# A change to a kernel

A Trainium2 kernel in raw Bass. Each change is traced through the code before it is run; then its result is given, and at the end why.

## The inputs

From the reference program:

~~~python
kernel_name = 'mk_xattn_ffn_d1_seqx_r4_1576ee'
_drawn_inputs = setup_inputs
def setup_inputs(seed: int=0):
    np.random.seed(seed)
    _w = jnp.asarray
    def _rec_inputs():
        import jax
        import jax.numpy as jnp
        _rk = jax.random.key(seed)
        x = 7.22e-05 + 1 * jax.random.normal(jax.random.fold_in(_rk, 1), (32, 128, 512), jnp.float32)
        _lenS = 128 - jax.random.randint(jax.random.fold_in(_rk, 7), (32,), 0, max(1, 128 // 4) + 1, jnp.int32)
        _lenS2 = 128 - jax.random.randint(jax.random.fold_in(_rk, 8), (32,), 0, max(1, 128 // 4) + 1, jnp.int32)
        _ctx_2048P = jax.random.normal(jax.random.fold_in(_rk, 11), (32, 16, 512), jnp.float32)
        _ctx_2048c = jax.random.dirichlet(jax.random.fold_in(_rk, 511), 0.3 * jnp.ones((16,), jnp.float32), (32, 128))
        _ctx_2048t = jnp.einsum('bsk,bkd->bsd', _ctx_2048c, _ctx_2048P)
        _ctx_2048t = _ctx_2048t * jax.lax.rsqrt(jnp.mean(jnp.square(_ctx_2048t)) + 1e-12) * 0.953939
        ctx_2048 = 4.13588e-05 + 0.999923 * (_ctx_2048t + 0.3 * jax.random.normal(jax.random.fold_in(_rk, 611), (32, 128, 512), jnp.float32))
        return (x, ctx_2048)
    x, ctx_2048 = _rec_inputs()
    def _L0_xattn_setup():
        import jax, jax.numpy as jnp
        import numpy as np
        N_HEAD = 8
        key = jax.random.key(seed)
        k1, k2, k3 = jax.random.split(key, 3)
        b, d, m = (4, 256, 512)
        c, n = (256, 512)
        q = jax.random.normal(k1, (b, d, m), dtype=jnp.float32)
        k = jax.random.normal(k2, (d // d * b, d, n), dtype=jnp.float32).reshape(b, d, n)
        v = jax.random.normal(k3, (b, c, n), dtype=jnp.float32)
        return {'q': q, 'k': k, 'v': v}
    _L0_xattn_all = _L0_xattn_setup()
    _L0_xattn_in = {k: v for k, v in _L0_xattn_all.items() if k in ()}
    del _L0_xattn_all
    def _L0_ffn_setup():
        import jax, jax.numpy as jnp
        import numpy as np
        DIM = 512
        HIDDEN = 2048
        NUM_EXPERTS = 2
        BATCH, SEQ = (4, 256)
        key = jax.random.key(seed)
        k1, k2, k3, k4 = jax.random.split(key, 4)
        x = jax.random.normal(k1, (BATCH, SEQ, DIM), dtype=jnp.float32)
        w_router = jax.random.normal(k2, (NUM_EXPERTS, DIM), dtype=jnp.float32) * (1.0 / np.sqrt(DIM))
        w_fc = jax.random.normal(k3, (NUM_EXPERTS, HIDDEN, DIM), dtype=jnp.float32) * (1.0 / np.sqrt(DIM))
        w_proj = jax.random.normal(k4, (NUM_EXPERTS, DIM, HIDDEN), dtype=jnp.float32) * (1.0 / np.sqrt(HIDDEN))
        return {'x': x, 'w_router': w_router, 'w_fc': w_fc, 'w_proj': w_proj}
    _L0_ffn_all = _L0_ffn_setup()
    _L0_ffn_in = {k: v for k, v in _L0_ffn_all.items() if k in ('w_router', 'w_fc', 'w_proj')}
    del _L0_ffn_all
    return {'x': x, 'ctx_2048': ctx_2048, 'L0_ffn_w_router': _L0_ffn_in['w_router'], 'L0_ffn_w_fc': _L0_ffn_in['w_fc'], 'L0_ffn_w_proj': _L0_ffn_in['w_proj']}
def setup_inputs(seed=0):
    import zlib
    import numpy as np
    out = dict(_drawn_inputs(seed))
    spreads = {}
    factors = {}
    for name, (base, spread) in spreads.items():
        noise = np.random.default_rng([zlib.crc32(name.encode()), seed]).standard_normal(out[name].shape)
        drawn = base * np.exp(spread * noise) if base else spread * noise
        out[name] = jnp.asarray(drawn.astype(out[name].dtype))
    for name, factor in factors.items():
        out[name] = (out[name] * factor).astype(out[name].dtype)
    return out
~~~

## The kernel

This version passes the check below. Parts that the changes do not touch are left out, as marked.

~~~python
from contextlib import ExitStack
import concourse.bass as bass
from concourse import mybir
ALU = mybir.AluOpType
ACT = mybir.ActivationFunctionType
AX = mybir.AxisListType
F32 = mybir.dt.float32
BF16 = mybir.dt.bfloat16
I32 = mybir.dt.int32
F32R = mybir.dt.float32r
P = 128
def wait(eng, sem, value):
    if not isinstance(value, int) or value > 0:
        eng.wait_ge(sem, value)
def build_program(nc, x, ctx, w_router, w_fc, w_proj, out):
    NB, D, M = x.shape
    H = 8
    DH = D // H
    NCH = M // P
    GH = 4
    NG = H // GH
    NQ = NG * NCH
    NE, HID, _ = w_fc.shape
    NTOK = NB * D
    CAP = NTOK + P
    NT = CAP // P
    KC = M // P
    HH = HID // 2
    HS = HH // 512
    HC = HH // P
    HI, LO = 0, 1
    ROW = M + 4
    LEAD = 4
    SPLIT = 6
    KR = SPLIT * DH
    EPS = 1e-5
    SCALE = 1.0 / float(DH) ** 0.5
    RING = 3
    K_PART = [0, 1, 0, 1, 2, 0]
    Q_PART = [0, 0, 1, 1, 0, 2]
    assert D == P and M == 512 and NQ == H and NB == NE * HID // P
    sorted_rows = nc.dram_tensor("sorted_rows", (CAP, ROW), F32, kind="Internal").ap()
    partial = nc.dram_tensor("partial", (CAP, M), F32, kind="Internal").ap()
    up_t = nc.dram_tensor("up_t", (2, P, NE, 2, KC, HH), F32, kind="Internal").ap()
    down_t = nc.dram_tensor("down_t", (2, P, NE, 2, HC, M), F32, kind="Internal").ap()
# ... lines 46 to 49 left out
    def wfc_block(n):
        return wfc_rows[(n // 8) % 2 * (HID // P) + n // 16 * HC + n % 8]
    def wpr_block(n):
        return wpr_rows[n // 4, :, bass.ds((n % 4) * 512, 512)]
    with ExitStack() as outer:
        def sem(name):
            return outer.enter_context(nc.semaphore(name))
        def psum(name, shape):
            return outer.enter_context(nc.psum_tensor(name, shape, F32))
        def keep(name, shape, dt):
            return outer.enter_context(nc.sbuf_tensor(name, shape, dt))
# ... lines 61 to 67 left out
        expert_of = keep("expert_of", [1, NT], I32)
        up_sb = keep("up_sb", [P, NE, 2, KC, HH], F32R)
        inner = ExitStack()
        def sb(name, shape, dt):
            return inner.enter_context(nc.sbuf_tensor(name, shape, dt))
        kst = sb("kst", [P, RING, H, M], BF16)
# ... lines 74 to 110 left out
        slot = sb("slot", [P, 1], I32)
# ... lines 112 to 115 left out
        starts = sb("starts", [1, NT], F32)
        wst = [sb("wst0", [P, 512], F32), sb("wst1", [P, 512], F32)]
        w_raw = [sb("w_raw0", [P, NCH, P], F32), sb("w_raw1", [P, NCH, P], F32)]
        w_hi = [sb("w_hi0", [P, NCH, P], F32R), sb("w_hi1", [P, NCH, P], F32R)]
        w_lo = [sb("w_lo0", [P, NCH, P], F32R), sb("w_lo1", [P, NCH, P], F32R)]
        inner.close()
        second = outer.enter_context(ExitStack())
        def sb2(name, shape, dt):
            return second.enter_context(nc.sbuf_tensor(name, shape, dt))
        down_sb = sb2("down_sb", [P, NE, 2, HC, M], F32R)
        part_in = sb2("part_in", [P, 3, M], F32)
        rows_in = sb2("rows_in", [P, 3, ROW], F32)
        f_ln = sb2("f_ln", [P, M], F32)
        f_lnt = sb2("f_lnt", [P, 2, KC, P], F32R)
        half_h = sb2("half_h", [P, 2, 512], F32)
        leaky = sb2("leaky", [P, 2, 512], F32)
        act = sb2("act", [P, 2, 512], F32)
        act_t = sb2("act_t", [P, 2, HC, P], F32R)
        absd = sb2("absd", [P, 1], F32)
# ... lines 135 to 141 left out
        at_bank, y_bank = a_bank[0:2], o_bank
# ... lines 143 to 146 left out
        v_const = sem("v_const")
# ... lines 148 to 163 left out
            sem(n) for n in ("ldiff_done", "one_done", "front_done", "back_done"))
        slot_done, count_done, token_done, row_done, scattered = (
            sem(n) for n in ("slot_done", "count_done", "token_done", "row_done", "scattered"))
        pad_a, pad_done, table_a, table_done, padded = (
            sem(n) for n in ("pad_a", "pad_done", "table_a", "table_done", "padded"))
        w_rounded = [sem("w_rounded0"), sem("w_rounded1")]
        w_split = [sem("w_split0"), sem("w_split1")]
        w_stored = [sem("w_stored0"), sem("w_stored1")]
        up_loaded = [sem("up_loaded0"), sem("up_loaded1")]
        down_loaded = [sem("down_loaded0"), sem("down_loaded1")]
        rows_loaded, part_loaded, part_stored = sem("rows_loaded"), sem("part_loaded"), sem("part_stored")
        f_hi_done, a_hi_done = sem("f_hi_done"), sem("a_hi_done")
        f_ln_done, f_t, f_t_moved = sem("f_ln_done"), sem("f_t"), sem("f_t_moved")
        h_done, half_done, leaky_done, act_done, a_t, a_t_moved = (
            sem(n) for n in ("h_done", "half_done", "leaky_done", "act_done", "a_t", "a_t_moved"))
        negd_done, absd_done, expd_done, den_done, top_done = (
            sem(n) for n in ("negd_done", "absd_done", "expd_done", "den_done", "top_done"))
        y_psum, y_done, y_stored = sem("y_psum"), sem("y_done"), sem("y_stored")
        y_summed, count_init, passed = sem("y_summed"), sem("count_init"), sem("passed")
        scalar_left, vector_left = sem("scalar_left"), sem("vector_left")
        def has(b):
            return not isinstance(b, int) or 0 <= b < NB
        def iterations(eng, emit):
            for it in range(-3, 2):
                emit(it)
            with eng.Fori(2, NB - 4) as it:
                emit(it)
            for it in range(NB - 4, NB + 1):
                emit(it)
        def tiles(eng, emit, after_first=None):
            for p in range(2):
                emit(p * NT)
                if after_first:
                    after_first(p)
                with eng.Fori(p * NT + 1, (p + 1) * NT - p) as n:
                    emit(n)
            emit(2 * NT - 1, more=False)
        def score_head(it, s):
            return (it + 1, s + LEAD) if s < H - LEAD else (it + 2, s + LEAD - H)
        MORE = NCH
        V_ORDER = [(s, j) for s in range(NQ) for j in range(NCH + (s in (0, 2, 4, 6)))]
        A_ORDER = [(s, j) for s in range(NQ) for j in range(GH + (s in (1, 3, 5, 6)))]
        def quad(it, s):
            return (it, s + 1) if s < NQ - 1 else (it + 1, 0)
        def v_exists(it, s, j):
            return has(score_head(it, s)[0]) if j < MORE else has(it + {0: -1, 2: -1, 4: 1, 6: 0}[s])
        def a_exists(it, s, j):
            return has(quad(it, s)[0]) if j < MORE else has(it + {1: 0, 3: 0, 5: 3, 6: -1}[s])
        def filled(order, exists, it, place):
            if not isinstance(it, int):
                return it * len(order) + (filled(order, exists, 2, place) - 2 * len(order))
            return sum(exists(t, *entry) for t in range(-3, NB + 1) for n, entry in enumerate(order)
                       if (t - it) * len(order) + n < place)
        def v_through(it, s, j):
            return filled(V_ORDER, v_exists, it, V_ORDER.index((s, j)) + 1)
        def a_through(it, s, j):
            return filled(A_ORDER, a_exists, it, A_ORDER.index((s, j)) + 1)
        def v_slot(it, s, j):
            n = V_ORDER.index((s, j))
            return v_bank[n % len(v_bank)], filled(V_ORDER, v_exists, it, n - len(v_bank) + 1)
        def a_slot(it, s, j):
            n = A_ORDER.index((s, j))
            return a_bank[n % len(a_bank)], filled(A_ORDER, a_exists, it, n - len(a_bank) + 1)
        def settled(eng):
            eng.sem_inc(passed, 1)
        block = outer.enter_context(nc.Block())
        @block.sync
        def _(sp):
            sp.dma_start(weighted[:, :], w_router[0].partition_broadcast(P)).then_inc(wr_loaded, 16)
            sp.dma_start(wdiff[:, :], w_router[1].partition_broadcast(P)).then_inc(wr_loaded, 16)
            def load_inputs(b):
                wait(sp, krest_done, b)
                wait(sp, k1_done, b)
                if not isinstance(b, int) or b > 0:
                    sp.wait_ge(a_read, a_through(b - 4, 5, MORE))
                sp.dma_start(c_in[:, :], ctx_dh[b]).then_inc(c_loaded, 16)
                wait(sp, q_done, b)
                sp.dma_start(x_in[:, :], x_dh[b]).then_inc(x_loaded, 16)
# ... lines 242 to 244 left out
            def step(it):
                if has(it + 2):
# ... lines 247 to 251 left out
                    for n, part in enumerate(K_PART):
# ... lines 253 to 256 left out
                        sp.dma_start(kst[n * DH:(n + 1) * DH, b % RING, :, :],
                                     kparts[:, part, :]).then_inc(k_stacked, 16)
                if has(it - 1):
                    if not isinstance(it, int) or it > 1:
                        sp.wait_ge(v_read, v_through(it - 1, 2, MORE))
                    sp.dma_start(x_res[:, :], x[it - 1]).then_inc(res_loaded, 16)
                if has(it + 2):
# ... lines 264 to 267 left out
                    for n, part in enumerate(Q_PART):
                        sp.dma_start(qst[n * DH:(n + 1) * DH, b % RING, :, :],
                                     qparts[:, part, :]).then_inc(q_stacked, 16)
                if has(it):
                    store_weights(it, 0)
# ... lines 273 to 282 left out
            def store_weights(it, w):
                if w == 0:
                    def dst(part):
                        return up_t[it // 16, :, (it // 8) % 2, part, :, bass.ds(it % 8 * P, P)]
                else:
                    def dst(part):
                        return down_t[(it % 4) // 2, :, it // 16, part, bass.ds((it % 2) * 4, 4),
                                      bass.ds((it // 4) % 4 * P, P)]
                sp.wait_ge(w_split[w], it + 1)
                settled(sp)
                sp.dma_start(dst(HI), w_hi[w][:, :, :].bitcast(F32)).then_inc(w_stored[w], 16)
                sp.dma_start(dst(LO), w_lo[w][:, :, :].bitcast(F32)).then_inc(w_stored[w], 16)
                if has(it + 1):
                    block_of = (wfc_block, wpr_block)[w]
                    sp.dma_start(wst[w][:, :], block_of(it + 1)).then_inc(wst_loaded[w], 16)
            iterations(sp, step)
            def load_up(p):
                for e in range(NE):
                    for part in (HI, LO):
                        sp.dma_start(up_sb[:, e, part, :, :].bitcast(F32), up_t[p, :, e, part, :, :]).then_inc(up_loaded[e], 16)
            def load_down(p):
                for e in range(NE):
                    for part in (HI, LO):
                        sp.dma_start(down_sb[:, e, part, :, :].bitcast(F32),
                                     down_t[p, :, e, part, :, :]).then_inc(down_loaded[e], 16)
            sp.wait_ge(w_stored[0], 32 * NB)
            load_up(0)
            sp.wait_ge(scalar_left, 1)
            sp.wait_ge(vector_left, 1)
            sp.wait_ge(scattered, 16 * NB)
            sp.wait_ge(padded, 16)
            def load_rows(n):
                if not isinstance(n, int) or n >= 3:
                    sp.wait_ge(y_done, n - 2)
                    settled(sp)
                wait(sp, rows_loaded, 16 * n)
                if not isinstance(n, int):
                    settled(sp)
                sp.dma_start(rows_in[:, n % 3, :],
                             sorted_rows[bass.ds(n % NT * P, P), :]).then_inc(rows_loaded, 16)
            def store_part(n):
                sp.wait_ge(y_done, n + 1)
                settled(sp)
                sp.dma_start(partial[bass.ds(n * P, P), :], y_out[:, :]).then_inc(part_stored, 16)
            def load_part(n):
                sp.wait_ge(part_loaded, 16 * (n - NT)) if not isinstance(n, int) or n > NT else None
                if not isinstance(n, int):
                    settled(sp)
                sp.dma_start(part_in[:, n % 3, :],
                             partial[bass.ds((n - NT) * P, P), :]).then_inc(part_loaded, 16)
            load_rows(0)
            sp.wait_ge(w_stored[1], 32 * NB)
            load_down(0)
            load_rows(1)
            load_rows(2)
            with sp.Fori(3, NT + 2) as n:
                load_rows(n)
                store_part(n - 3)
            sp.wait_ge(h_done, HS * NT)
            load_up(1)
            sp.wait_ge(y_psum, HS * NT)
            load_down(1)
            store_part(NT - 1)
            sp.wait_ge(part_stored, 16 * NT)
            load_part(NT)
            load_part(NT + 1)
            with sp.Fori(NT + 2, 2 * NT) as n:
                load_rows(n)
                load_part(n)
        @block.gpsimd
        def _(pool):
# ... lines 354 to 365 left out
            def power(dst, var, tmp, have, mid, done, b):
                pool.wait_ge(have, b + 1)
                settled(pool)
                pool.tensor_scalar(tmp[:, :], var, EPS, None, ALU.add).then_inc(mid, 1)
                pool.wait_ge(mid, b + 1)
                pool.tensor_tensor(dst, tmp[:, :], neghalf[:, :], ALU.pow).then_inc(done, 1)
            def values(it, b, g):
                wait(pool, pv_done, NQ * (b - 1) + NCH * (g + 1))
                pool.wait_ge(a_read, a_through(it - 1, 5, MORE))
                pool.tensor_copy(vt[:, g * GH:(g + 1) * GH, :, 0:DH],
                                 vt_next[:, b % RING, g * GH:(g + 1) * GH, :, :]).then_inc(v_half[g], 1)
            def split_weights(it, w):
                pool.wait_ge(w_rounded[w], it + 1)
                wait(pool, w_stored[w], 32 * it)
                pool.tensor_tensor(w_lo[w][:, :, :], w_raw[w][:, :, :], w_hi[w][:, :, :].bitcast(F32),
                                   ALU.subtract).then_inc(w_split[w], 1)
            def place(it, b):
                pool.wait_ge(a_read, a_through(it, 6, MORE))
                wait(pool, scattered, 16 * b)
                settled(pool)
                pool.tensor_tensor(ahead[:, :], ranks[:, 0:1], count1[:, :], ALU.add).then_inc(front_done, 1)
                pool.tensor_scalar(back[:, :], token[:, :], -float(CAP - 1), None, ALU.add).then_inc(back_done, 1)
                pool.wait_ge(front_done, 2 * b + 1)
                settled(pool)
# ... lines 390 to 401 left out
                settled(pool)
                pool.tensor_copy(slot[:, :], slot_f[:, :]).then_inc(slot_done, 1)
                pool.tensor_scalar(token[:, :], token[:, :], float(P), None, ALU.add).then_inc(token_done, 1)
                pool.tensor_tensor(count1[:, :], count1[:, :], ranks[:, 1:2], ALU.add).then_inc(count_done, 1)
# ... lines 406 to 459 left out
        def _(sc):
            def exps(it, s):
                b, q = quad(it, s)
                if not has(b):
                    return
                for hh in range(GH):
                    sc.wait_ge(a_filled, a_through(it, s, hh))
                    if hh == 0:
                        wait(sc, pv_done, b * NQ + q - 3)
                    nc.scalar.activation(probs[:, q % 4, hh, :], a_slot(it, s, hh)[0][:, :], ACT.Exp,
                                         scale=SCALE).then_inc(a_read, 1)
# ... lines 471 to 508 left out
            def take_weights(it, s):
                w = s // 2
                sc.wait_ge(a_filled, a_through(it, s, MORE))
                wait(sc, w_split[w], it)
                nc.scalar.activation(w_raw[w][:, :, :],
                                     a_slot(it, s, MORE)[0][:, :].rearrange("p (k n) -> p k n", k=NCH),
                                     ACT.Copy).then_inc(a_read, 1)
            def round_weights(it, s):
                w = s // 2
                sc.wait_ge(a_read, a_through(it, s, MORE))
                wait(sc, w_stored[w], 32 * it)
                nc.scalar.activation(w_hi[w][:, :, :], w_raw[w][:, :, :], ACT.Copy).then_inc(w_rounded[w], 1)
            def o_evac(b, g):
                sc.wait_ge(pv_done, NQ * b + NCH * (g + 1))
                if not isinstance(b, int) or b > 0:
                    sc.wait_ge(v_filled, v_through(b, 0, MORE) if g else v_through(b - 1, 6, MORE))
                nc.scalar.activation(o_sb[:, g, :], o_bank[:, :], ACT.Copy).then_inc(o_moved[g], 1)
            iterations(sc, step)
            nc.scalar.activation(left_mark[:, :], neghalf[:, :], ACT.Copy).then_inc(scalar_left, 1)
            sc.wait_ge(vector_left, 1)
            def round_rows(n):
                sc.wait_ge(f_t, n + 1)
                wait(sc, h_done, HS * n)
                nc.scalar.activation(f_lnt[:, HI, :, :], xt_bank[:, :].rearrange("p (k n) -> p k n", k=KC),
                                     ACT.Copy).then_inc(f_hi_done, 1)
            def tile(n, more=True):
                sc.wait_ge(absd_done, n + 1)
                wait(sc, den_done, n)
                nc.scalar.activation(expd[:, :], absd[:, :], ACT.Exp, scale=-1.0).then_inc(expd_done, 1)
                def turned(hs):
                    m = n * HS + hs
                    sc.wait_ge(a_t, m + 1)
                    wait(sc, y_psum, m - 1)
                    nc.scalar.activation(act_t[:, HI, 4 * hs:4 * hs + 4, :],
                                         at_bank[hs % 2][:, :].rearrange("p (k n) -> p k n", k=4),
                                         ACT.Copy).then_inc(a_hi_done, 1)
                def slice_(hs):
                    m = n * HS + hs
                    sc.wait_ge(h_done, m + 1)
                    nc.scalar.activation(half_h[:, hs % 2, :], h_bank[hs % 2][:, :], ACT.Copy,
                                         scale=0.5).then_inc(half_done, 1)
                    sc.wait_ge(leaky_done, m + 1)
                    wait(sc, a_t, m - 1)
                    nc.scalar.activation(act[:, hs % 2, :], leaky[:, hs % 2, :], ACT.Square).then_inc(act_done, 1)
                slice_(0)
                turned(0)
                slice_(1)
                if more:
                    round_rows(n + 1)
                turned(1)
            round_rows(0)
            tiles(sc, tile)
        @block.tensor
        def _(pe):
            pe.wait_ge(const_ready, 6)
            pe.wait_ge(v_const, 2)
            def transposed(src, dst, done):
                for k in range(NCH):
                    last = nc.tensor.transpose(dst[:, k * P:(k + 1) * P], src[:, k * P:(k + 1) * P], ident[:, :])
                last.then_inc(done, 1)
            def score(it, s, j):
                b, h = score_head(it, s)
                if h == 0 and j == 0:
                    pe.wait_ge(k_stacked, 16 * SPLIT * (b + 1))
                    pe.wait_ge(q_stacked, 16 * SPLIT * (b + 1))
                bank, before = v_slot(it, s, j)
                wait(pe, v_read, before)
                nc.tensor.matmul(bank[:, :], qst[0:KR, b % RING, h, j * P:(j + 1) * P],
                                 kst[0:KR, b % RING, h, :], start=True, stop=True).then_inc(v_filled, 1)
            def shift(it, s, hh):
                b, q = quad(it, s)
                h, c = (q // NCH) * GH + hh, q % NCH
                if q == 0 and hh == 0:
                    pe.wait_ge(c_stacked, 32 * (b + 1))
                bank, before = a_slot(it, s, hh)
                wait(pe, a_read, before)
                nc.tensor.matmul(bank[:, :], kst[0:KR + 2, b % RING, h, c * P:(c + 1) * P],
                                 qst[0:KR + 2, b % RING, h, :], start=True, stop=True).then_inc(a_filled, 1)
            def product(b, q):
                g, c = q // NCH, q % NCH
                pe.wait_ge(a_read, a_through(b, q - 1, GH - 1) if q else a_through(b - 1, NQ - 1, GH - 1))
                if c == 0:
                    pe.wait_ge(v_half[g], b + 1)
                    if g == 0:
# ... lines 593 to 595 left out
                for hh in range(GH):
                    last = nc.tensor.matmul(o_bank[32 * hh:32 * hh + 32, :], vt[:, g * GH + hh, c, :],
                                            probs[:, q % 4, hh, :], start=(c == 0), stop=(c == NCH - 1))
                last.then_inc(pv_done, 1)
            def more_for_scalar(it, s):
                if (s, MORE) not in A_ORDER or not a_exists(it, s, MORE):
                    return
                bank, before = a_slot(it, s, MORE)
                if s == 1 or s == 3:
                    pe.wait_ge(wst_loaded[s // 2], 16 * (it + 1))
                    wait(pe, a_read, before)
                    transposed(wst[s // 2], bank, a_filled)
                if s == 5:
                    pe.wait_ge(c_loaded, 16 * (it + 4))
                    wait(pe, a_read, before)
                    transposed(c_in, bank, a_filled)
                if s == 6:
                    pe.wait_ge(one_done, it)
                    wait(pe, a_read, before)
                    nc.tensor.matmul(bank[:, 0:1], upper[:, :], to_one[:, :], start=True, stop=True)
                    nc.tensor.matmul(bank[:, 1:2], ones[:, :], to_one[:, :], start=True,
                                     stop=True).then_inc(a_filled, 1)
            def more_for_vector(it, s):
                if (s, MORE) not in V_ORDER or not v_exists(it, s, MORE):
                    return
                bank, before = v_slot(it, s, MORE)
                wait(pe, v_read, before)
                if s == 0:
                    pe.wait_ge(o_moved[1], it)
                    transposed(o_sb[:, 1, :], bank, v_filled)
                if s == 2:
                    pe.wait_ge(v_read, v_through(it, 0, MORE))
                    for k in range(NCH):
                        last = nc.tensor.transpose(bank[:, k * P:(k + 1) * P], o_norm[:, k, :], ident[:, :])
                    last.then_inc(v_filled, 1)
                if s == 4:
                    pe.wait_ge(v_read, v_through(it, 3, NCH - 1))
                    pe.wait_ge(head_copied, it + 2)
                    nc.tensor.transpose(bank[0:H * NCH, 0:P], maxes[:, :], ident[:, :]).then_inc(v_filled, 1)
                if s == 6:
                    pe.wait_ge(o_moved[0], it + 1)
                    transposed(o_sb[:, 0, :], bank, v_filled)
            def step(it):
                for s in range(NQ):
                    for j in range(NCH):
                        if a_exists(it, s, j):
                            shift(it, s, j)
                        if v_exists(it, s, j):
                            score(it, s, j)
                    more_for_scalar(it, s)
                    if has(it):
                        product(it, s)
                    more_for_vector(it, s)
            iterations(pe, step)
            pe.wait_ge(scalar_left, 1)
            pe.wait_ge(vector_left, 1)
            pe.wait_ge(table_done, 1)
            def flip(n):
                pe.wait_ge(f_ln_done, n + 1)
                wait(pe, f_t_moved, n)
                transposed(f_ln, xt_bank, f_t)
            PRODUCTS = ((HI, HI), (LO, HI), (HI, LO))
            def tile(n, more=True):
                expert = pe.value_load(expert_of[0:1, bass.ds(n % NT, 1)], min_val=0, max_val=NE - 1)
                def up(hs):
                    m = n * HS + hs
                    wait(pe, leaky_done, m - 1)
                    for k in range(KC):
                        for a, w in PRODUCTS:
                            last = nc.tensor.matmul(h_bank[hs % 2][:, :], f_lnt[:, a, k, :],
                                                    up_sb[:, expert, w, k, hs * 512:(hs + 1) * 512],
                                                    start=(k == 0 and (a, w) == PRODUCTS[0]),
                                                    stop=(k == KC - 1 and (a, w) == PRODUCTS[-1]))
                    last.then_inc(h_done, 1)
                pe.wait_ge(f_t_moved, n + 1)
                if isinstance(n, int) and n % NT == 0:
                    pe.wait_ge(up_loaded[0], 32 * (n // NT + 1))
                up(0)
                before = expert_before(n)
                down(n - 1, before, 0)
                turn(n, 0)
                up(1)
                if more:
                    flip(n + 1)
                down(n - 1, before, 1)
                turn(n, 1)
            def expert_before(n):
                if isinstance(n, int) and n == 0:
                    return None
                return pe.value_load(expert_of[0:1, bass.ds((n + NT - 1) % NT, 1)], min_val=0, max_val=NE - 1)
            def turn(n, hs):
                m = n * HS + hs
                pe.wait_ge(act_done, m + 1)
                wait(pe, a_t_moved, m - 1)
                transposed(act[:, hs % 2, :], at_bank[hs % 2], a_t)
            def down(n, expert, hs):
                if isinstance(n, int) and n < 0:
                    return
                if isinstance(n, int) and n % NT == 0 and hs == 0:
                    pe.wait_ge(down_loaded[0], 32 * (n // NT + 1))
                pe.wait_ge(a_t_moved, n * HS + hs + 1)
                if hs == 0:
                    wait(pe, y_done, n)
                for k in range(4 * hs, 4 * hs + 4):
                    for a, w in PRODUCTS:
                        last = nc.tensor.matmul(y_bank[:, :], act_t[:, a, k, :], down_sb[:, expert, w, k, :],
                                                start=(k == 0 and (a, w) == PRODUCTS[0]),
                                                stop=(k == HC - 1 and (a, w) == PRODUCTS[-1]))
                last.then_inc(y_psum, 1)
            flip(0)
            for p in range(2):
                tile(p * NT)
                pe.wait_ge(up_loaded[1], 32 * (p + 1))
                tile(p * NT + 1)
                pe.wait_ge(down_loaded[1], 32 * (p + 1))
                with pe.Fori(p * NT + 2, (p + 1) * NT - p) as n:
                    tile(n)
            tile(2 * NT - 1, more=False)
            before = expert_before(2 * NT)
            down(2 * NT - 1, before, 0)
            down(2 * NT - 1, before, 1)
        @block.vector
        def _(dve):
            nc.vector.memset(kst[KR:KR + 2, :, :, :], 1.0).then_inc(v_const, 1)
            nc.vector.memset(vt[:, :, :, DH:2 * DH], 1.0).then_inc(v_const, 1)
            nc.vector.memset(count1[:, :], 0.0).then_inc(count_init, 1)
            nc.vector.memset(pad_row[:, :], 0.0).then_inc(pad_a, 1)
            dve.wait_ge(const_ready, 6)
            nc.vector.tensor_copy(token[:, :], ident_i[:, :]).then_inc(count_init, 1)
            nc.vector.tensor_copy(starts[:, :], starts_i[:, :]).then_inc(table_a, 1)
            dve.wait_ge(wr_loaded, 32)
            nc.vector.tensor_tensor(wdiff[:, :], wdiff[:, :], weighted[:, :], ALU.subtract).then_inc(wdiff_ready, 1)
            dve.wait_ge(count_init, 2)
            dve.wait_ge(wdiff_ready, 1)
            def norm(it, s, b, g):
                dve.wait_ge(v_filled, v_through(it, s, MORE))
                got = v_slot(it, s, MORE)[0][:, :].rearrange("p (j h r) -> p j h r", j=NCH, h=GH)
                nc.vector.reciprocal(rsum[:, :, :], got[:, :, :, DH]).then_inc(rsum_done[g], 1)
                dve.wait_ge(rsum_done[g], b + 1)
                nc.vector.tensor_tensor(
                    o_norm[:, :, g * GH * DH:(g + 1) * GH * DH].rearrange("p j (h r) -> p j h r", h=GH),
                    got[:, :, :, 0:DH], rsum[:, :, :].unsqueeze(3).to_broadcast([P, NCH, GH, DH]),
                    ALU.mult).then_inc(v_read, 1)
            def maxima(it, s):
                _, h = score_head(it, s)
                dst = max_head if h < LEAD else maxes
                for j in range(NCH):
                    dve.wait_ge(v_filled, v_through(it, s, j))
                    nc.vector.reduce_max(dst[:, h * NCH + j:h * NCH + j + 1], v_slot(it, s, j)[0][:, :],
                                         AX.X).then_inc(v_read, 1)
            def step(it):
                b = it + 3
                for s in range(NQ):
# ... lines 749 to 766 left out
                        route(it - 1)
                    if s == 4 and has(it + 1):
                        shifts(it, it + 1)
                    if s == 5 and has(b):
                        dve.wait_ge(rstd1_done, b + 1)
                        wait(dve, q1_done, b)
                        wait(dve, qrest_done, b)
                        nc.vector.tensor_scalar(qf[:, :], x_in[:, :], mv1[:, 0:1], rstd1[:, 0:1], ALU.subtract,
                                                ALU.mult).then_inc(q_done, 1)
                    if s == 6 and has(it):
                        norm(it, s, it, 0)
            def middle(it, b):
                dve.wait_ge(v_filled, v_through(it, 2, MORE))
                dve.wait_ge(res_loaded, 16 * (b + 1))
                wait(dve, scattered, 16 * b)
                nc.vector.tensor_tensor(row[:, 0:M], v_slot(it, 2, MORE)[0][:, :], x_res[:, :],
                                        ALU.add).then_inc(v_read, 1)
                dve.wait_ge(v_read, v_through(it, 2, MORE))
                nc.vector.bn_stats(stats2[:, :], row[:, 0:M]).then_inc(stats2_done, 1)
                dve.wait_ge(stats2_done, b + 1)
                settled(dve)
                nc.vector.bn_aggr(row[:, M:M + 2], stats2[:, :]).then_inc(mv2_done, 1)
            def route(b):
                dve.wait_ge(mv2_done, b + 1)
                nc.vector.scalar_tensor_tensor(out=weighted[:, :], in0=row[:, 0:M], scalar=row[:, M:M + 1],
                                               in1=wdiff[:, :], op0=ALU.subtract, op1=ALU.mult,
                                               accum_out=row[:, M + 2:M + 3]).then_inc(ldiff_done, 1)
                dve.wait_ge(ldiff_done, b + 1)
                wait(dve, slot_done, b)
                nc.vector.tensor_scalar(to_one[:, :], row[:, M + 2:M + 3], 0.0, None, ALU.is_gt).then_inc(one_done, 1)
            def shifts(it, b):
                dve.wait_ge(v_filled, v_through(it, 4, MORE))
                wait(dve, c_stacked, 32 * b)
                top = v_slot(it, 4, MORE)[0][0:H * NCH, 0:P]
                nc.vector.tensor_scalar(cparts[:, 0, :], top, -1.0, None, ALU.mult).then_inc(c1_done, 1)
                dve.wait_ge(c1_done, b + 1)
                nc.vector.scalar_tensor_tensor(out=crest[:, :], in0=top, scalar=-1.0, in1=cparts[:, 0, :],
                                               op0=ALU.mult, op1=ALU.subtract).then_inc(v_read, 1)
# ... lines 805 to 811 left out
            dve.wait_ge(table_a, 1)
            nc.vector.tensor_scalar(expert_of[:, :], starts[:, :], pad_f[0:1, 0:1], None, ALU.is_gt).then_inc(table_done, 1)
            dve.wait_ge(padded, 16)
            nc.vector.tensor_copy(left_mark2[:, :], neghalf[:, :]).then_inc(vector_left, 1)
            dve.wait_ge(scalar_left, 1)
            def normalise(i):
                dve.wait_ge(rows_loaded, 16 * (i + 1))
                wait(dve, f_t, i)
                nc.vector.tensor_scalar(f_ln[:, :], rows_in[:, i % 3, 0:M], rows_in[:, i % 3, M:M + 1],
                                        rows_in[:, i % 3, M + 1:M + 2], ALU.subtract,
                                        ALU.mult).then_inc(f_ln_done, 1)
                wait(dve, absd_done, i)
                nc.vector.tensor_scalar(negd[:, :], rows_in[:, i % 3, M + 2:M + 3], -1.0, None,
                                        ALU.mult).then_inc(negd_done, 1)
                dve.wait_ge(negd_done, i + 1)
                wait(dve, expd_done, i)
                nc.vector.tensor_tensor(absd[:, :], rows_in[:, i % 3, M + 2:M + 3], negd[:, :],
                                        ALU.max).then_inc(absd_done, 1)
            def take(i):
                dve.wait_ge(f_t, i + 1)
                dve.wait_ge(f_hi_done, i + 1)
                nc.vector.tensor_tensor(f_lnt[:, LO, :, :], xt_bank[:, :].rearrange("p (k n) -> p k n", k=KC),
                                        f_lnt[:, HI, :, :].bitcast(F32), ALU.subtract).then_inc(f_t_moved, 1)
            def leak(i, hs):
                n = i * HS + hs
                dve.wait_ge(half_done, n + 1)
                wait(dve, act_done, n - 1)
                nc.vector.tensor_tensor(leaky[:, hs % 2, :], h_bank[hs % 2][:, :], half_h[:, hs % 2, :],
                                        ALU.max).then_inc(leaky_done, 1)
            def turned(i, hs):
                dve.wait_ge(a_hi_done, i * HS + hs + 1)
                nc.vector.tensor_tensor(act_t[:, LO, 4 * hs:4 * hs + 4, :],
                                        at_bank[hs % 2][:, :].rearrange("p (k n) -> p k n", k=4),
                                        act_t[:, HI, 4 * hs:4 * hs + 4, :].bitcast(F32),
                                        ALU.subtract).then_inc(a_t_moved, 1)
            def weigh(i):
                dve.wait_ge(expd_done, i + 1)
                nc.vector.tensor_scalar(den[:, :], expd[:, :], 1.0, None, ALU.add).then_inc(den_done, 1)
                dve.wait_ge(den_done, i + 1)
                nc.vector.reciprocal(top_w[:, :], den[:, :]).then_inc(top_done, 1)
            def sum_up(i, second):
                dve.wait_ge(y_psum, (i + 1) * HS)
                dve.wait_ge(top_done, i + 1)
                if not second or (isinstance(i, int) and i == NT):
                    wait(dve, part_stored, 16 * i)
                else:
                    dve.wait_ge(y_stored, 16 * (i - NT))
                so_far = rows_in[:, i % 3, 0:M]
                if second:
                    dve.wait_ge(part_loaded, 16 * (i - NT + 1))
                    so_far = part_in[:, i % 3, :]
                nc.vector.scalar_tensor_tensor(out=y_out[:, :], in0=y_bank[:, :], scalar=top_w[:, 0:1],
                                               in1=so_far, op0=ALU.mult, op1=ALU.add).then_inc(y_summed, 1)
                nc.vector.tensor_copy(y_token[:, :], rows_in[:, i % 3, M + 3:M + 4].bitcast(I32)).then_inc(y_done, 1)
            def tile(i, second_before, more=True):
                leak(i, 0)
                if more:
                    normalise(i + 1)
                turned(i, 0)
                leak(i, 1)
                if more:
                    take(i + 1)
                if not isinstance(i, int) or i > 0:
                    sum_up(i - 1, second_before)
                weigh(i)
                turned(i, 1)
            normalise(0)
            take(0)
            for p in range(2):
                tile(p * NT, False)
                tile(p * NT + 1, p == 1)
                with dve.Fori(p * NT + 2, (p + 1) * NT - p) as n:
                    tile(n, p == 1)
            tile(2 * NT - 1, True, more=False)
            sum_up(2 * NT - 1, True)
_INS = ["x", "ctx_2048", "L0_ffn_w_router", "L0_ffn_w_fc", "L0_ffn_w_proj"]
def kernel(**inputs):
    import concourse.bacc as bacc
    import numpy as np
    from concourse import mybir as _mybir
    from concourse.bass_utils import run_bass_kernel_spmd
    nc = bacc.Bacc("TRN2", target_bir_lowering=False, num_devices=1)
    arrays, args = {}, []
    for name in _INS:
        a = np.ascontiguousarray(inputs[name])
        arrays[f"in_{name}"] = a
        args.append(nc.dram_tensor(f"in_{name}", a.shape, _mybir.dt.from_np(a.dtype), kind="ExternalInput").ap())
    batches, rows, feats = inputs["x"].shape
    out = nc.dram_tensor("out", (batches * rows, feats), _mybir.dt.float32, kind="ExternalOutput").ap()
    build_program(nc, *args, out)
    r = run_bass_kernel_spmd(nc, [arrays], core_ids=[0])
    return r.results[0]["out"].reshape(batches, rows, feats)
~~~

## The check

Each version is built for the chip and then run in the instruction-level simulator with its race detector on. The run must end, and the outputs must be finite and agree with the reference within bounds. A version can fail by a data race, a semaphore race, a deadlock, NaN or inf, wrong values, a read of memory that it has not written, or a refusal by the build. The simulator fills memory that was never written with NaN and refuses most reads of bytes that still belong to an earlier tile.

## Change 1, to the kernel above

~~~diff
--- before.py
+++ after.py
@@ -122,7 +122,7 @@
         second = outer.enter_context(ExitStack())
         def sb2(name, shape, dt):
             return second.enter_context(nc.sbuf_tensor(name, shape, dt))
-        down_sb = sb2("down_sb", [P, NE, 2, HC, M], F32R)
+        down_sb = sb2("down_sb", [P, 3, 2, HC, M], F32R)
         part_in = sb2("part_in", [P, 3, M], F32)
         rows_in = sb2("rows_in", [P, 3, ROW], F32)
         f_ln = sb2("f_ln", [P, M], F32)
@@ -170,7 +170,7 @@
         w_split = [sem("w_split0"), sem("w_split1")]
         w_stored = [sem("w_stored0"), sem("w_stored1")]
         up_loaded = [sem("up_loaded0"), sem("up_loaded1")]
-        down_loaded = [sem("down_loaded0"), sem("down_loaded1")]
+        down_loaded = [sem("down_loaded0"), sem("down_loaded1"), sem("down_loaded2")]
         rows_loaded, part_loaded, part_stored = sem("rows_loaded"), sem("part_loaded"), sem("part_stored")
         f_hi_done, a_hi_done = sem("f_hi_done"), sem("a_hi_done")
         f_ln_done, f_t, f_t_moved = sem("f_ln_done"), sem("f_t"), sem("f_t_moved")
@@ -190,14 +190,6 @@
                 emit(it)
             for it in range(NB - 4, NB + 1):
                 emit(it)
-        def tiles(eng, emit, after_first=None):
-            for p in range(2):
-                emit(p * NT)
-                if after_first:
-                    after_first(p)
-                with eng.Fori(p * NT + 1, (p + 1) * NT - p) as n:
-                    emit(n)
-            emit(2 * NT - 1, more=False)
         def score_head(it, s):
             return (it + 1, s + LEAD) if s < H - LEAD else (it + 2, s + LEAD - H)
         MORE = NCH
@@ -229,6 +221,8 @@
         block = outer.enter_context(nc.Block())
         @block.sync
         def _(sp):
+            sp.sem_inc(up_loaded[1], 1)
+            sp.sem_inc(down_loaded[1], 1)
             sp.dma_start(weighted[:, :], w_router[0].partition_broadcast(P)).then_inc(wr_loaded, 16)
             sp.dma_start(wdiff[:, :], w_router[1].partition_broadcast(P)).then_inc(wr_loaded, 16)
             def load_inputs(b):
@@ -300,11 +294,11 @@
                 for e in range(NE):
                     for part in (HI, LO):
                         sp.dma_start(up_sb[:, e, part, :, :].bitcast(F32), up_t[p, :, e, part, :, :]).then_inc(up_loaded[e], 16)
-            def load_down(p):
-                for e in range(NE):
-                    for part in (HI, LO):
-                        sp.dma_start(down_sb[:, e, part, :, :].bitcast(F32),
-                                     down_t[p, :, e, part, :, :]).then_inc(down_loaded[e], 16)
+            def load_down(p, e):
+                slot = e if p == 0 else 2 - e
+                for part in (HI, LO):
+                    sp.dma_start(down_sb[:, slot, part, :, :].bitcast(F32),
+                                 down_t[p, :, e, part, :, :]).then_inc(down_loaded[slot], 16)
             sp.wait_ge(w_stored[0], 32 * NB)
             load_up(0)
             sp.wait_ge(scalar_left, 1)
@@ -331,17 +325,19 @@
                 sp.dma_start(part_in[:, n % 3, :],
                              partial[bass.ds((n - NT) * P, P), :]).then_inc(part_loaded, 16)
             load_rows(0)
+            load_rows(1)
             sp.wait_ge(w_stored[1], 32 * NB)
-            load_down(0)
-            load_rows(1)
+            load_down(0, 0)
             load_rows(2)
+            load_down(0, 1)
+            load_down(1, 0)
             with sp.Fori(3, NT + 2) as n:
                 load_rows(n)
                 store_part(n - 3)
             sp.wait_ge(h_done, HS * NT)
             load_up(1)
             sp.wait_ge(y_psum, HS * NT)
-            load_down(1)
+            load_down(1, 1)
             store_part(NT - 1)
             sp.wait_ge(part_stored, 16 * NT)
             load_part(NT)
@@ -557,11 +553,13 @@
                     round_rows(n + 1)
                 turned(1)
             round_rows(0)
-            tiles(sc, tile)
+            tile(0)
+            with sc.Fori(1, 2 * NT - 1) as n:
+                tile(n)
+            tile(2 * NT - 1, more=False)
         @block.tensor
         def _(pe):
             pe.wait_ge(const_ready, 6)
-            pe.wait_ge(v_const, 2)
             def transposed(src, dst, done):
                 for k in range(NCH):
                     last = nc.tensor.transpose(dst[:, k * P:(k + 1) * P], src[:, k * P:(k + 1) * P], ident[:, :])
@@ -580,6 +578,8 @@
                 h, c = (q // NCH) * GH + hh, q % NCH
                 if q == 0 and hh == 0:
                     pe.wait_ge(c_stacked, 32 * (b + 1))
+                    if isinstance(b, int) and b == 0:
+                        pe.wait_ge(v_const, 2)
                 bank, before = a_slot(it, s, hh)
                 wait(pe, a_read, before)
                 nc.tensor.matmul(bank[:, :], kst[0:KR + 2, b % RING, h, c * P:(c + 1) * P],
@@ -655,8 +655,8 @@
                 wait(pe, f_t_moved, n)
                 transposed(f_ln, xt_bank, f_t)
             PRODUCTS = ((HI, HI), (LO, HI), (HI, LO))
-            def tile(n, more=True):
-                expert = pe.value_load(expert_of[0:1, bass.ds(n % NT, 1)], min_val=0, max_val=NE - 1)
+            def tile(n, p, more=True):
+                expert = expert_of_tile(n)
                 def up(hs):
                     m = n * HS + hs
                     wait(pe, leaky_done, m - 1)
@@ -667,56 +667,56 @@
                                                     start=(k == 0 and (a, w) == PRODUCTS[0]),
                                                     stop=(k == KC - 1 and (a, w) == PRODUCTS[-1]))
                     last.then_inc(h_done, 1)
+                first = isinstance(n, int) and n % NT == 0
                 pe.wait_ge(f_t_moved, n + 1)
-                if isinstance(n, int) and n % NT == 0:
-                    pe.wait_ge(up_loaded[0], 32 * (n // NT + 1))
+                if first:
+                    pe.wait_ge(up_loaded[0], 32 * (p + 1))
+                pe.wait_ge(up_loaded[1], expert * 32 + (32 * p + 1))
                 up(0)
-                before = expert_before(n)
-                down(n - 1, before, 0)
+                if not first:
+                    before = expert_of_tile(n - 1)
+                    down(n - 1, p, before, 0)
                 turn(n, 0)
                 up(1)
                 if more:
                     flip(n + 1)
-                down(n - 1, before, 1)
+                if not first:
+                    down(n - 1, p, before, 1)
                 turn(n, 1)
-            def expert_before(n):
-                if isinstance(n, int) and n == 0:
-                    return None
-                return pe.value_load(expert_of[0:1, bass.ds((n + NT - 1) % NT, 1)], min_val=0, max_val=NE - 1)
+            def expert_of_tile(n):
+                return pe.value_load(expert_of[0:1, bass.ds((n + NT) % NT, 1)], min_val=0, max_val=NE - 1)
             def turn(n, hs):
                 m = n * HS + hs
                 pe.wait_ge(act_done, m + 1)
                 wait(pe, a_t_moved, m - 1)
                 transposed(act[:, hs % 2, :], at_bank[hs % 2], a_t)
-            def down(n, expert, hs):
-                if isinstance(n, int) and n < 0:
-                    return
-                if isinstance(n, int) and n % NT == 0 and hs == 0:
-                    pe.wait_ge(down_loaded[0], 32 * (n // NT + 1))
+            def down(n, p, expert, hs):
+                if hs == 0:
+                    if isinstance(n, int) and n % NT == 0:
+                        pe.wait_ge(down_loaded[2 * p], 32)
+                    pe.wait_ge(down_loaded[1], expert * 32 + (32 * p + 1))
+                    wait(pe, y_done, n)
+                place = expert if p == 0 else expert * -1 + 2
                 pe.wait_ge(a_t_moved, n * HS + hs + 1)
-                if hs == 0:
-                    wait(pe, y_done, n)
                 for k in range(4 * hs, 4 * hs + 4):
                     for a, w in PRODUCTS:
-                        last = nc.tensor.matmul(y_bank[:, :], act_t[:, a, k, :], down_sb[:, expert, w, k, :],
+                        last = nc.tensor.matmul(y_bank[:, :], act_t[:, a, k, :], down_sb[:, place, w, k, :],
                                                 start=(k == 0 and (a, w) == PRODUCTS[0]),
                                                 stop=(k == HC - 1 and (a, w) == PRODUCTS[-1]))
                 last.then_inc(y_psum, 1)
             flip(0)
             for p in range(2):
-                tile(p * NT)
-                pe.wait_ge(up_loaded[1], 32 * (p + 1))
-                tile(p * NT + 1)
-                pe.wait_ge(down_loaded[1], 32 * (p + 1))
-                with pe.Fori(p * NT + 2, (p + 1) * NT - p) as n:
-                    tile(n)
-            tile(2 * NT - 1, more=False)
-            before = expert_before(2 * NT)
-            down(2 * NT - 1, before, 0)
-            down(2 * NT - 1, before, 1)
+                end = (p + 1) * NT
+                tile(p * NT, p)
+                tile(p * NT + 1, p)
+                with pe.Fori(p * NT + 2, end - 1) as n:
+                    tile(n, p)
+                tile(end - 1, p, more=(p == 0))
+                before = expert_of_tile(end - 1)
+                down(end - 1, p, before, 0)
+                down(end - 1, p, before, 1)
         @block.vector
         def _(dve):
-            nc.vector.memset(kst[KR:KR + 2, :, :, :], 1.0).then_inc(v_const, 1)
             nc.vector.memset(vt[:, :, :, DH:2 * DH], 1.0).then_inc(v_const, 1)
             nc.vector.memset(count1[:, :], 0.0).then_inc(count_init, 1)
             nc.vector.memset(pad_row[:, :], 0.0).then_inc(pad_a, 1)
@@ -773,6 +773,8 @@
                         wait(dve, qrest_done, b)
                         nc.vector.tensor_scalar(qf[:, :], x_in[:, :], mv1[:, 0:1], rstd1[:, 0:1], ALU.subtract,
                                                 ALU.mult).then_inc(q_done, 1)
+                    if s == 5 and isinstance(it, int) and it == -3:
+                        nc.vector.memset(kst[KR:KR + 2, :, :, :], 1.0).then_inc(v_const, 1)
                     if s == 6 and has(it):
                         norm(it, s, it, 0)
             def middle(it, b):
@@ -863,7 +865,7 @@
                 nc.vector.scalar_tensor_tensor(out=y_out[:, :], in0=y_bank[:, :], scalar=top_w[:, 0:1],
                                                in1=so_far, op0=ALU.mult, op1=ALU.add).then_inc(y_summed, 1)
                 nc.vector.tensor_copy(y_token[:, :], rows_in[:, i % 3, M + 3:M + 4].bitcast(I32)).then_inc(y_done, 1)
-            def tile(i, second_before, more=True):
+            def tile(i, second, more=True):
                 leak(i, 0)
                 if more:
                     normalise(i + 1)
@@ -871,19 +873,20 @@
                 leak(i, 1)
                 if more:
                     take(i + 1)
-                if not isinstance(i, int) or i > 0:
-                    sum_up(i - 1, second_before)
+                if not isinstance(i, int) or i % NT:
+                    sum_up(i - 1, second)
                 weigh(i)
                 turned(i, 1)
             normalise(0)
             take(0)
             for p in range(2):
-                tile(p * NT, False)
+                end = (p + 1) * NT
+                tile(p * NT, p == 1)
                 tile(p * NT + 1, p == 1)
-                with dve.Fori(p * NT + 2, (p + 1) * NT - p) as n:
+                with dve.Fori(p * NT + 2, end - 1) as n:
                     tile(n, p == 1)
-            tile(2 * NT - 1, True, more=False)
-            sum_up(2 * NT - 1, True)
+                tile(end - 1, p == 1, more=(p == 0))
+                sum_up(end - 1, p == 1)
 _INS = ["x", "ctx_2048", "L0_ffn_w_router", "L0_ffn_w_fc", "L0_ffn_w_proj"]
 def kernel(**inputs):
     import concourse.bacc as bacc
~~~

### Trace

1. The hunks, in order.
- `down_sb` grows from NE = 2 to 3 slots, so every later `sb2` buffer moves up.
- `down_loaded` gains a third semaphore. The helper `tiles` is removed.
- SP adds 1 to `up_loaded[1]` and `down_loaded[1]` before its first DMA.
- `load_down(p, e)` maps pass 1 to slot `2 - e`. `load_rows(1)` moves above the `w_stored[1]` wait, and `load_down(1, 0)` is issued early.
- ScalarE runs a single loop from 1 to 2*NT-2.
- PE's `v_const` wait moves into `shift`. PE's `tile` and `down` take `p` and wait per expert, and each pass ends with its own `down`.
- The `kst` memset moves to step -3, s = 5.
- DVE's `tile` sums inside a pass only.

2. Constants: NB = 32, CAP = 4096 + 128, NT = 33, HID = 2048, HH = 1024, HS = 2, HC = 8, KC = 4, DH = 16, KR = 96.

3. Does `pe.wait_ge(v_const, 2)` still cover the ones? The first read of rows 96:98 of `kst` is `shift(-1, 7, 0)`, where `quad` gives (0, 0). That is exactly b == 0, q == 0, hh == 0. `score` reads only `kst[0:KR]`, so it does not need the ones. `product` reads `vt` after that shift on the same queue. DVE reaches the memset at it = -3 after `q_done`, before PE needs it. PE does not wait on `v_const` at -3, so there is no cycle. This closes at the moved wait.

4. Up weights, with `up_loaded[1]` starting at 1.
- Pass 0 brings it to 33 and pass 1 to 65. PE waits for `expert * 32 + (32 * p + 1)`: 1 or 33, then 33 or 65.
- Expert 1 therefore always waits for both DMAs of its pass.
- Expert 0 uses `up_loaded[0]`, waited at n = 0 (32) and n = 33 (64).
- `load_up(1)` follows `h_done` >= 66.
- The Trainium skill's DMA page says a DMA semaphore must be 0 at first DMA use and waited in multiples of 16. Here it is 1. The added 1 precedes the DMAs on the same sequencer, and 33 still needs both full counts. The arithmetic holds; the departure remains a risk.

5. Down weights.
- Pass 0: expert 0 in slot 0, expert 1 in slot 1. Pass 1: `expert * -1 + 2` gives slot 2 for expert 0 and slot 1 for expert 1. `load_down` uses the same map.
- Slot 2 is waited by `down_loaded[2]` >= 32 at n = 33; slot 1 by 33, then 65.
- Slot 1 is overwritten only after `y_psum` >= 66, when pass 0's last `down` is complete.
- The early `load_down(1, 0)` reads `down_t` after `w_stored[1]` >= 1024.
The slots agree.

6. Is there a deadlock at the pass boundary?
- PE `tile(32, 0)` flips row 33, then `down(32)` needs `y_done` 32 and `a_t_moved` 66.
- DVE in tile 32 runs `normalise(33)`, `take(33)`, `sum_up(31)`, `weigh(32)`, `turned(32, 1)`, then `sum_up(32)`. So `y_done` 32 arrives before `down(32)` needs it.
- `load_rows(33)` needs `y_done` 31, given in tile 31.
- `sum_up(32)` needs `part_stored` 512. The store of part 31 is the last trip, n = 34, which waits for `y_done` 32.
- `store_part(32)` then gives 528, which `sum_up(33)` waits for in tile 34.
- ScalarE at n = 33 waits `y_psum` >= 65, which `down(32, 0)` gives.
No cycle is seen.

7. DVE's last trips: the pass 1 loop runs n = 35 to 64, summing 34 to 63. `tile(65)` sums 64 and the tail sums 65. Each of the 66 sums occurs once. `top_w` for tile i is read before `weigh(i+1)`, or after `weigh(end-1)` with its `top_done` wait.

8. Space: `down_sb` 98304 and `up_sb` 65536 give 163840. Add `part_in` 6144, `rows_in` 6192, `f_ln` 2048, `f_lnt` 4096, `half_h`, `leaky` and `act` 12288, `act_t` 8192: 202800 bytes. The limit is about 212992. The left-out buffers prevent a full total, and nothing printed exceeds the limit.

9. Which bytes do the moved buffers now cover? `second` reuses the region of `inner`, which was closed. Counting offsets from `inner`'s base, assuming stack placement:
- Before, `rows_in` started at 71680 and `act_t` ended at 104496.
- Now `rows_in` starts at 104448, `f_ln` at 110640, `half_h` at 116784, `leaky` at 120880, `act` at 124976, and `act_t` ends at 137264.
`inner` ends with `w_hi1` and `w_lo1`, printed last and 2048 bytes each, with `w_lo0` between them.

10. Who still reads `w_hi1` and `w_lo1`? The final `store_weights(31, 1)` DMAs, completing as `w_stored[1]`. The printed wait for 32 * NB comes after `load_rows(0)` and now `load_rows(1)`. Does another wait order early FFN writes?
- `load_up(0)` waits only for `w_stored[0]`; `normalise(0)` waits `rows_loaded` >= 16; `up(0)` waits `up_loaded`; ScalarE's `half_h` waits `h_done`.
- `round_weights(31, .)` reaches only 32 * 31.
- `scalar_left`, `vector_left`, `scattered` and `padded` do not count that store.
So `f_ln`, `f_lnt`, `half_h`, `leaky`, `act` and `act_t` can be written with no wait on `w_stored[1]`. The Trainium skill says same-queue DMAs are not ordered in completion.

11. Do the bytes meet? Lines 74 to 110 are left out, so the exact end of `inner` cannot be formed. Sizes implied by printed uses: `kst` and `qst` 49152, `probs` 16384 if BF16, the input, part and row tiles near 40000, and the weight tiles 16384. That puts the end near 125000. `w_hi1` would lie near 119000, inside `half_h`, and `w_lo1` near 123000, inside `leaky`. The old layout stopped at 104496, below both. The overlap is probable, not proved.

12. Weighing: counts, slots and loop ends close. The semaphore that starts at 1 and register products with -1 are lesser risks. The foremost risk is the shifted FFN scratch over the last weight store's source, which `w_stored[1]` counts, a wait that FFN tile 0's writers do not pass. The forecast is a data race, with real doubt because the layout is partly unseen.

Verdict before the run: it fails with a data race (chance of passing: 45 in 100).

### Result

The version passed the check.

## Why change 1 passed

A near version failed with a semaphore race:

~~~text
SemaphoreRace: PE (I-8166) waits for semaphore $166 down_loaded0 >= 32, which can be met by SP (I-569) (incremented it to 16), SP (I-570) (incremented it to 32) and also by SP (I-575) (incremented it to 48), SP (I-576) (incremented it to 64): on hardware the wait may pass after either.
~~~

From that version to this one:

~~~diff
--- before.py
+++ after.py
@@ -171,5 +171,5 @@
         w_stored = [sem("w_stored0"), sem("w_stored1")]
         up_loaded = [sem("up_loaded0"), sem("up_loaded1")]
-        down_loaded = [sem("down_loaded0"), sem("down_loaded1")]
+        down_loaded = [sem("down_loaded0"), sem("down_loaded1"), sem("down_loaded2")]
         rows_loaded, part_loaded, part_stored = sem("rows_loaded"), sem("part_loaded"), sem("part_stored")
         f_hi_done, a_hi_done = sem("f_hi_done"), sem("a_hi_done")
@@ -299,5 +299,5 @@
                 for part in (HI, LO):
                     sp.dma_start(down_sb[:, slot, part, :, :].bitcast(F32),
-                                 down_t[p, :, e, part, :, :]).then_inc(down_loaded[e], 16)
+                                 down_t[p, :, e, part, :, :]).then_inc(down_loaded[slot], 16)
             sp.wait_ge(w_stored[0], 32 * NB)
             load_up(0)
@@ -694,5 +694,5 @@
                 if hs == 0:
                     if isinstance(n, int) and n % NT == 0:
-                        pe.wait_ge(down_loaded[0], 32 * (p + 1))
+                        pe.wait_ge(down_loaded[2 * p], 32)
                     pe.wait_ge(down_loaded[1], expert * 32 + (32 * p + 1))
                     wait(pe, y_done, n)
~~~

The easiest break is expert 0's down weights, because `load_down(1, 0)` is now issued before `load_rows(3)`, while pass 0 is still running. Two things keep it right: `slot = e if p == 0 else 2 - e` gives that load slot 2, and `.then_inc(down_loaded[slot], 16)` counts it on `down_loaded[2]`.

The near version already had the slot but counted on `down_loaded[e]`. Slot 0's two DMAs and slot 2's two DMAs then all raised `down_loaded0`, to 16, 32, 48 and 64, with no wait between the pairs for the first pair to land or for PE to pass its wait; only a wait on `rows_loaded`, in `load_rows(2)`, stands there. The message says PE's wait for 32 can be met by I-569 and I-570 and also by I-575 and I-576. The rule comes from that message, and the Trainium skill's DMA page agrees: two DMAs in flight on one semaphore can fill each other's count, so 32 need not mean that slot 0 has landed.

Now `pe.wait_ge(down_loaded[2 * p], 32)` waits on a semaphore that exactly two DMAs raise in the whole run: `down_loaded[0]` for pass 0, `down_loaded[2]` for pass 1. Expert 1 still shares `down_loaded[1]` between passes, but `sp.wait_ge(y_psum, HS * NT)` stands before `load_down(1, 1)`. All of pass 0's `down` products, and the waits before them, are over by then.

On a chip. No chip run of this version is shown, and a pass in the simulator leaves that open.

The trace in hindsight. Steps 10 and 11 carried the forecast. Step 10 asked for a wait on `w_stored[1]` in the writers of the first tile and found none, and the printed lines show none. Step 11 is a false step: it called the overlap "probable" from guessed sizes, and the sizes it lists add up to about 122000, not 125000. The run reports no race; where the buffers fall is not shown by the printed lines, so the overlap was a guess and should have weighed little.



Step 5 reached the deciding place, and its slots and counts are right: `down_loaded[2]` >= 32 at n = 33, slot 1 by 33 then 65. It ended on "The slots agree" without saying why a separate semaphore is needed. The lines `load_down(0, 0)` and `load_down(1, 0)`, with no wait between them for the first to land or for PE to pass its wait, show that. Step 4 is likewise sound: the initial 1 is a departure from the skill page's "must be 0", and the checker accepted it.

To carry over. When a load is moved ahead of the last use of an earlier load's data, check that it has its own buffer, and, if a reader waits for less than the total of both, either its own semaphore or a wait before it, for the earlier load to land or for its reader to pass its wait, since a partial count shared by two DMAs in flight identifies neither.
